# A change to a kernel

A Trainium2 kernel in raw Bass. Each change is traced through the code before it is run; then its result is given, and at the end why.

## The inputs

From the reference program:

~~~python
kernel_name = 'mk_flamingo_gated_d2_seqx_r4_d7c4d1'
~~~

The reference program's inputs, by name, type and shape:

~~~text
x: float32 [4, 1024, 256]
ctx_768: float32 [4, 77, 192]
g_xattn: float32 [2]
g_ffn: float32 [2]
L0_xattn_Wq: float32 [256, 256]
L0_xattn_bq: float32 [256]
L0_xattn_Wk: float32 [192, 256]
L0_xattn_bk: float32 [256]
L0_xattn_Wv: float32 [192, 256]
L0_xattn_bv: float32 [256]
L0_ffn_gate_w: float32 [8, 256]
L0_ffn_w1: float32 [8, 512, 256]
L0_ffn_w2: float32 [8, 256, 512]
L0_ffn_w3: float32 [8, 512, 256]
L1_xattn_Wq: float32 [256, 1024]
L1_xattn_Wk: float32 [192, 1024]
L1_xattn_Wv: float32 [192, 1024]
L1_xattn_Wo: float32 [1024, 256]
L1_xattn_bo: float32 [256]
L1_ffn_gate_w: float32 [8, 256]
L1_ffn_w_gate: float32 [8, 1024, 256]
L1_ffn_w_up: float32 [8, 1024, 256]
L1_ffn_w_down: float32 [8, 256, 1024]
~~~

## The kernel

This version passes the check below. Parts that the changes do not touch are left out, as marked.

~~~python
from contextlib import ExitStack
import concourse.bass as bass
from concourse import mybir
F32 = mybir.dt.float32
F16 = mybir.dt.float16
BF16 = mybir.dt.bfloat16
I32 = mybir.dt.int32
U32 = mybir.dt.uint32
ALU = mybir.AluOpType
ACT = mybir.ActivationFunctionType
AX = mybir.AxisListType
P = 128
B, S, D = 4, 1024, 256
LK, DC = 77, 192
NKEY = B * LK
T = B * S // P
KD = D // P
E = 8
F0 = 512
F1 = 1024
# ... lines 21 to 33 stand in the diff
DUMP = 3 * P
NB0 = (2 * B * S + E * (BR - 1)) // BR
W0E = 2 * KD * F0 + (F0 // P) * D
def wait(e, sem, value):
    if not isinstance(value, int) or value > 0:
        e.wait_ge(sem, value)
class Chain:
    def __init__(self, engine, sem, turn, steps):
        self.engine, self.sem, self.base, self.steps, self.n = engine, sem, turn * steps, steps, 0
# ... lines 43 to 48 left out
def pipeline(e, n, depth, work, unroll=2, straight=False):
    def step(j, phase):
        for lag, fn in work:
# ... lines 52 to 61 left out
    if turns:
        with e.Fori(0, turns) as u:
            for c in range(unroll):
# ... lines 65 to 70 stand in the diff
    return pe.matmul(o, ll, rh, start=False, stop=stop)
def least(a, limit):
    return min(a, limit) if isinstance(a, int) else a
def in_order(e, steps, order, n, straight=False):
    pipeline(e, n, max(lag for _, lag in order) + 1, [(lag, steps[name]) for name, lag in order], straight=straight)
# ... lines 76 to 79 left out
def program(nc, a, out, tab, n0_rows, x1_rows, n_rows):
    ctx = ExitStack()
    with ctx:
        def sb(name, shape, dt=F32, on=ctx, side=None):
            return on.enter_context(nc.sbuf_tensor(name, shape, dt, side=side))
        def ps(name, shape, dt=F32, on=ctx):
            return on.enter_context(nc.psum_tensor(name, shape, dt))
        def sem(name):
            return ctx.enter_context(nc.semaphore(name))
        X = sb("X", [P, T, D])
        ident = sb("ident", [P, P])
        th = sb("th", [P, 4])
# ... lines 92 to 96 left out
        Wh = sb("Wh", [P, E * W0E], F16, l0)
        Wl = sb("Wl", [P, E * W0E], F16, l0)
        blkrow = sb("blkrow", [P, NB0], I32, l0)
        blkw = sb("blkw", [P, NB0], I32, l0)
        a0 = ExitStack()
        stage = sb("stage", [P, 2, W0E], F32, a0)
        ctxT = stage[:, 0, 0:2 * NKEY].rearrange("p (k n) -> p k n", k=2)
# ... lines 104 to 113 stand in the diff
        c0h = sb("c0h", [1, NKEY], F16, a0)
# ... lines 115 to 122 stand in the diff
        reg8 = sb("reg8", [P, E], F32, a0)
        thr = sb("thr", [P, E, B * S // BR], F32, a0)
# ... lines 125 to 132 left out
        xc = sb("xc", [P, 2, GT, D], F32, a0)
        xth = sb("xth", [P, 2, KD, GT * P], F16, a0)
# ... lines 135 to 142 stand in the diff
        top = sb("top", [P, T, E], F32, a0)
        ix = sb("ix", [P, GT, E], U32, a0)
# ... lines 145 to 160 left out
        gap = sb("gap", [P, 2, GT], F32, a0)
        gape = sb("gape", [P, 2, GT], F32, a0)
        share = sb("share", [P, GT], F32, a0)
        pa = ExitStack()
        psT = ps("psT", [P, KD, GT * P], F32, pa)
        psS = ps("psS", [P, 512], F32, pa)
        psP = ps("psP", [P, GT * P], F32, pa)
        psO = ps("psO", [P, GT, D], F32, pa)
        psL = ps("psL", [P, 512], F32, pa)
# ... lines 170 to 173 left out
        s_w2 = sem("s_w2")
        s_setpe = sem("s_setpe")
        s_setdve = sem("s_setdve")
        s_setact = sem("s_setact")
        s_pc = sem("s_pc")
# ... lines 179 to 188 stand in the diff
        s_xn = [sem(f"s_xn{n}") for n in range(2)]
        s_xt = [sem(f"s_xt{n}") for n in range(2)]
# ... lines 191 to 194 left out
        s_sub = sem("s_sub")
        s_exp = sem("s_exp")
        s_cf = sem("s_cf")
        s_pt = sem("s_pt")
# ... lines 199 to 212 left out
        s_keep = sem("s_keep")
        s_gap = sem("s_gap")
# ... lines 215 to 232 stand in the diff
        fill = spare[:, 0:2 * NTAB].bitcast(I32).rearrange("p (i c) -> p i c", c=2)
        zeros = spare[:, 2 * NTAB:2 * NTAB + D]
        zeros3 = zeros.unsqueeze(1).to_broadcast([P, DUMP // P, D])
        n0v = n0_rows[0:B * S, :].rearrange("(t p) d -> p t d", p=P)
        x1v = x1_rows[0:B * S, :].rearrange("(t p) d -> p t d", p=P)
        with nc.Block() as block:
            @block.sync
            def _(sp):
                sp.dma_start(ctxT[:, 0, :], a["ctxT"][0:P, :]).then_inc(s_w, 16)
                sp.dma_start(ctxT[0:DC - P, 1, :], a["ctxT"][P:DC, :]).then_inc(s_w, 16)
                sp.dma_start(wk[:, 0, :], a["wk0"][0:P, :]).then_inc(s_w, 16)
                sp.dma_start(wk[0:DC - P, 1, :], a["wk0"][P:DC, :]).then_inc(s_w, 16)
                sp.dma_start(X[:, 0:GT, :], xv[:, 0:GT, :]).then_inc(s_x[0], 16)
                sp.dma_start(wv[:, 0, :], a["wv0"][0:P, :]).then_inc(s_w2, 16)
                sp.dma_start(wv[0:DC - P, 1, :], a["wv0"][P:DC, :]).then_inc(s_w2, 16)
                sp.dma_start(bvs[:], a["bv0"]).then_inc(s_w2, 16)
                for g in range(1, NG):
                    sp.dma_start(X[:, GT * g:GT * g + GT, :], xv[:, GT * g:GT * g + GT, :]).then_inc(s_x[g], 16)
# ... lines 251 to 258 stand in the diff
                    sp.wait_ge(s_xn[1], GT * g + GT)
                    sp.dma_start(n0v[:, tiles, :], xc[:, g % 2, :, :]).then_inc(s_n0[g % 2], 16)
                    sp.dma_start(x1v[:, tiles, :], X[:, tiles, :]).then_inc(s_keep, 16)
                load_weights(0, 0)
                sp.wait_ge(s_pc, 10)
                sp.dma_start(tab.rearrange("(p i) c -> p (i c)", p=P), fill.rearrange("p i c -> p (i c)")).then_inc(s_tab, 16)
                for rows in (n0_rows, x1_rows):
                    sp.dma_start(rows[B * S:B * S + DUMP, :].rearrange("(n p) d -> p n d", p=P), zeros3).then_inc(s_tab, 16)
# ... lines 267 to 273 left out
            W2_ALL = 9 * 16
            @block.gpsimd
            def _(pool):
                ch = Chain(pool, s_pc, 0, 9)
# ... lines 278 to 284 stand in the diff
                ch(pool.affine_select(out=trib[:], in_=onesb[:], compare_op=ALU.is_gt, fill=0.0,
# ... lines 286 to 299 left out
                pool.memset(zeros, 0.0).then_inc(s_pc, 1)
                def rstd_of(n):
                    def run(g, par):
                        pool.wait_ge(s_mv[n], GT * g + GT)
                        wait(pool, s_xn[n], GT * (g - 1))
                        pool.tensor_scalar(rstd[n][:, par, :], mv[n][:, par, :, 1], EPS, None, ALU.add).then_inc(s_rstd[n], 1)
# ... lines 306 to 315 stand in the diff
                    if g == 0:
                        pool.wait_ge(s_tab, 16 * 3)
                    for k in range(GT):
                        for c in range(2):
# ... lines 320 to 326 stand in the diff
            @block.scalar
            def _(act):
                act.dma_start(wqT, a["wqT0"].rearrange("(k p) d -> p k d", p=P)).then_inc(s_w2, 16)
                act.dma_start(bks[:], a["bk0"]).then_inc(s_w2, 16)
                act.dma_start(bqs[:], a["bq0"]).then_inc(s_w2, 16)
# ... lines 332 to 347 stand in the diff
                        if n == 0:
# ... lines 349 to 353 left out
                        for i in range(GT):
                            dst = xa[:, i, :] if n == 0 else xc[:, par, i, :]
# ... lines 356 to 361 stand in the diff
                        act.wait_ge(s_xt[0], KD * g + k + 1)
                        act.activation(xth[:, par, k, :], psT[:, k, :], ACT.Copy, scale=SX).then_inc(s_xh[0], 1)
                def high_out(g, par):
                    wait(act, s_lg, g - 1)
# ... lines 366 to 380 stand in the diff
                    act.activation(gape[:, par, :], gap[:, par, :], ACT.Exp).then_inc(s_gape, 1)
                def probs_high(g, par):
                    wait(act, s_av, g)
                    act.wait_ge(s_pt, g + 1)
                    act.activation(pth[:], psP[0:LK, :], ACT.Copy, scale=SP).then_inc(s_pth, 1)
# ... lines 386 to 394 stand in the diff
            def _(pe):
                pe.wait_ge(s_w, 4 * 16)
                for m in range(KD):
                    pe.matmul(psT[:, m, 0:NKEY], wk[:, 0, m * P:(m + 1) * P], ctxT[:, 0, :], start=True, stop=False)
                    pe.matmul(psT[:, m, 0:NKEY], wk[0:DC - P, 1, m * P:(m + 1) * P], ctxT[0:DC - P, 1, :],
                              start=False, stop=True).then_inc(s_setpe, 1)
                pe.wait_ge(s_w2, W2_ALL)
                pe.wait_ge(s_pc, 9)
                pe.wait_ge(s_setact, 2)
                for m in range(KD):
# ... lines 405 to 407 left out
                    last.then_inc(s_setpe, 1)
                for k in range(KD):
                    last = pe.matmul(psL[0:1, 0:NKEY], bqs[:, k:k + 1], KT[:, k, :], start=(k == 0), stop=(k == KD - 1))
                last.then_inc(s_setpe, 1)
                freed = (s_xl, s_xh[1])
                def transposes(n):
                    def run(g, par):
                        pe.wait_ge(s_xn[n], GT * g + GT)
                        src = xa[:, :, :] if n == 0 else xc[:, par, :, :]
                        for k in range(KD):
# ... lines 418 to 420 left out
                            begun = before(g, mine, other, PE0_ORDER, NG)
                            if begun > 0:
                                pe.wait_ge(freed[1 - n], KD * (begun - 1) + k + 1)
# ... lines 424 to 443 stand in the diff
                        t = slice(i * P, (i + 1) * P)
                        keys = bass.ds(b * LK, LK)
                        pe.matmul(o, onesh[:], c0h[:, keys], start=True, stop=False)
                        pe.matmul(o, onesh[:], c0l[:, keys], start=False, stop=False)
                        for k in range(KD):
# ... lines 449 to 454 stand in the diff
                    for i in range(GT):
                        last = pe.transpose(psP[0:LK, i * P:(i + 1) * P], pr[:, par, i, :], ident[:])
                    last.then_inc(s_pt, 1)
                def attend(g, par):
                    pe.wait_ge(s_ptl, g + 1)
                    wait(pe, s_res, GT * g)
                    if g == 0:
                        pe.wait_ge(s_setdve, KD + 1 + B)
# ... lines 463 to 467 left out
                def logits(g, par):
# ... lines 469 to 476 left out
                def ranks(g, par):
# ... lines 478 to 486 left out
                Vh2 = Vh[:, :, :].rearrange("p b d -> p (b d)")
                Vl2 = Vl[:, :, :].rearrange("p b d -> p (b d)")
                steps = dict(transposes_in=transposes(0), transposes_out=transposes(1), scores=scores,
                             transpose_probs=transpose_probs, attend=attend, logits=logits, ranks=ranks)
# ... lines 491 to 503 stand in the diff
                            dve.wait_ge(s_x[g], 16)
                        else:
                            dve.wait_ge(s_res, GT * g + GT)
                        rows = X[:, bass.ds(GT * g, GT), :]
                        for i in range(GT):
                            dve.bn_stats(st[n][:, i, :], rows[:, i, :]).then_inc(s_st[n], 1)
# ... lines 510 to 513 left out
                def shift_of(n):
                    def run(g, par):
                        dve.wait_ge(s_rstd[n], 3 * g + 2)
# ... lines 517 to 522 stand in the diff
                        dve.scalar_tensor_tensor(xtl[:, par, k, :], psT[:, k, :], SX, xth[:, par, k, :],
                                                 ALU.mult, ALU.subtract).then_inc(s_xl, 1)
                scores4 = psS[:, 0:GT * LK].rearrange("p (i k) -> p i k", i=GT)
# ... lines 526 to 561 stand in the diff
                        last = dve.max(top[:, GT * g + i, :], psL[:, i * E:(i + 1) * E])
                    last.then_inc(s_cho, 1)
                def top_experts(g, par):
                    dve.wait_ge(s_cho, 4 * g + 1)
                    for i in range(GT):
                        last = dve.max_index(ix[:, i, :], top[:, GT * g + i, :], psL[:, i * E:(i + 1) * E])
                    last.then_inc(s_cho, 1)
                def top_floats(g, par):
                    dve.wait_ge(s_cho, 4 * g + 2)
                    dve.tensor_copy(ixf[:], ix[:]).then_inc(s_cho, 1)
                def one_hot(g, par):
# ... lines 573 to 577 left out
                def chosen(g, par):
# ... lines 579 to 581 left out
                    dve.tensor_tensor(both[:], pick[:, 0, tiles, :], pick[:, 1, tiles, :], ALU.add).then_inc(s_both, 1)
                def add_base(g, par):
                    tiles = slice(GT * g, GT * g + GT)
                    dve.wait_ge(s_rk, g + 1)
                    dve.tensor_tensor(rank[:, tiles, :], psR[:, 0:GT * E].rearrange("p (i e) -> p i e", i=GT),
                                      base[:].unsqueeze(1).to_broadcast([P, GT, E]), ALU.add).then_inc(s_row, 1)
                    dve.wait_ge(s_row, 4 * g + 1)
                    dve.tensor_tensor(base[:], base[:], psR[:, GT * E:GT * E + E], ALU.add).then_inc(s_row, 1)
                def own_ranks(g, par):
# ... lines 591 to 595 left out
                def own_rows(g, par):
                    dve.wait_ge(s_row, 4 * g + 3)
                    wait(dve, s_slot, g)
                    dve.tensor_reduce(slotf[:], prod[:], AX.X, ALU.add).then_inc(s_row, 1)
                def place(g, par):
# ... lines 601 to 603 left out
                def gap_of(g, par):
                    dve.wait_ge(s_cho, 4 * g + 1)
                    tiles = slice(GT * g, GT * g + GT)
                    dve.tensor_tensor(gap[:, par, :], top[:, tiles, 1], top[:, tiles, 0], ALU.subtract).then_inc(s_gap, 1)
                def share_sum(g, par):
                    dve.wait_ge(s_gape, g + 1)
                    dve.tensor_scalar(share[:], gape[:, par, :], 1.0, None, ALU.add).then_inc(s_wt, 1)
                def share_of(g, par):
                    dve.wait_ge(s_wt, 4 * g + 1)
                    dve.reciprocal(share[:], share[:]).then_inc(s_wt, 1)
                def weight_first(g, par):
                    dve.wait_ge(s_wt, 4 * g + 2)
                    dve.tensor_scalar(tokf[:, GT * g:GT * g + GT, 0, 1], share[:], th[:, 2:3], 1.0 / (SH * SW),
                                      ALU.mult, ALU.mult).then_inc(s_wt, 1)
                def weight_second(g, par):
                    tiles = slice(GT * g, GT * g + GT)
                    dve.wait_ge(s_wt, 4 * g + 3)
                    dve.tensor_tensor(tokf[:, tiles, 1, 1], gape[:, par, :], tokf[:, tiles, 0, 1], ALU.mult).then_inc(s_wt, 1)
                tokf = tokw[:].rearrange("p t c n -> p (t c n)").bitcast(F32).rearrange("p (t c n) -> p t c n", t=T, c=2)
                def values_low(g, par):
                    for b in range(B if g == 0 else 0):
# ... lines 625 to 636 stand in the diff
                ch(dve.tensor_tensor(cnt[:], base[:], reg8[:], ALU.subtract))
                ch(dve.tensor_tensor(more[:], cnt[:].unsqueeze(2).to_broadcast([P, E, B * S // BR]), thr[:], ALU.is_gt))
                ch(dve.tensor_reduce(nblk[:], more[:], AX.X, ALU.add))
                ch(dve.tensor_tensor(tri8n[:], tri8[:], nblk[:].unsqueeze(1).to_broadcast([P, E, E]), ALU.mult))
                ch(dve.tensor_reduce(cum[:], tri8n[:], AX.X, ALU.add))
                jj = iotaj[:].unsqueeze(2).to_broadcast([P, NB0, E])
# ... lines 643 to 656 left out
        HF = FT // 2
        UP, DOWN = KD * F0, 2 * KD * F0
# ... lines 659 to 669 left out
        H, DH = 16, 64
        HP = H // 2
        SK = 64.0
# ... lines 673 to 678 left out
        PIECES = [("ctx1", "ctxT", NKEY, SK), ("wk1", "wk1", H * DH, SW), ("wv1", "wv1", H * DH, SW),
# ... lines 680 to 718 left out
        with nc.Block() as block:
# ... lines 720 to 744 left out
            def _(pool):
# ... lines 746 to 752 left out
                def add(j, ph):
# ... lines 754 to 763 left out
            def _(pe):
# ... lines 765 to 772 left out
                def up(half):
                    def run(j, par):
# ... lines 775 to 779 left out
                        for psum, off in ((psG, 0), (psU, UP)):
                            for f in range(HF):
                                for k in range(KD):
                                    at = bass.ds(w + (off + k * F0 + (half * HF + f) * P), P)
# ... lines 784 to 787 left out
                def down(j, par):
# ... lines 789 to 792 left out
                    for n in range(NB):
                        rows = slice(n * P, (n + 1) * P)
                        for f in range(FT):
                            at = bass.ds(w + (DOWN + f * D), D)
# ... lines 797 to 801 left out
            def _(act):
# ... lines 803 to 807 left out
                    def run(j, par):
                        act.wait_ge(b_g[half], j + 1)
                        act.activation(sil[:, half, :, :], psG[half][:, :, :], ACT.Silu, scale=1.0 / (SX * SW))\
                           .then_inc(b_sil[half], 1)
                    return run
                def results(j, par):
# ... lines 814 to 816 left out
                    for n in range(NB):
                        last = act.activation(yo[:, par, n, :], psY[par][:, n, :], ACT.Copy,
                                              scale=tabsf[:, bass.ds(j * (2 * NB) + (2 * n + 1), 1)])
                    last.then_inc(b_yo, 1)
                def high_piece(j, par):
# ... lines 822 to 824 left out
                    name, _, _, scale = PIECES[i]
# ... lines 826 to 831 left out
            def _(dve):
# ... lines 833 to 850 left out
                def low_piece(j, par):
# ... lines 852 to 854 left out
                    name, _, _, scale = PIECES[i]
# ... lines 856 to 862 left out
        CK = H * LK
        KM, KR = P // 2, LK - P // 2
        NC = HP + 2
        QK = CK // 4
# ... lines 867 to 899 left out
        def in_v2(m, odd):
            at = ((m % (HP // 2)) * 2 + odd) * KR
            return slice(at, at + KR)
        with nc.Block() as block:
# ... lines 904 to 919 left out
            def _(pe):
                cth, ctl = split1["ctx1"]
                for m in range(HP):
                    for turn, (name, psum) in enumerate((("wk1", psM), ("wv1", psN))):
# ... lines 924 to 926 left out
                        for rows, k in ((P, 0), (DC - P, 1)):
                            at = k * H * DH + m * P
# ... lines 929 to 1102 left out
                def rstd_of(n):
                    def run(t, par):
                        pool.wait_ge(c_mv[n], 2 * t + 2)
                        pool.tensor_scalar(rs1[n][:, par, :], mv1[n][:, par, 1:2], EPS, None, ALU.add).then_inc(c_rs[n], 1)
                        pool.wait_ge(c_rs[n], 2 * t + 1)
                        pool.tensor_tensor(rs1[n][:, par, :], rs1[n][:, par, :], mhalf[:, 0:1], ALU.pow).then_inc(c_rs[n], 1)
                    return run
# ... lines 1110 to 1141 left out
                    def run(t, par):
                        a_, b_ = CH[n]
                        act.wait_ge(c_pt[n], t + 1)
                        wait(act, c_av[n], t)
                        act.activation(pt1[:, a_:b_, 0, :], psP1[n % 2][:, 0:b_ - a_, :], ACT.Copy, scale=SP).then_inc(c_ph, 1)
                    return run
                def exps(half):
                    def run(t, par):
                        act.wait_ge(c_sub[half], t + 1)
                        wait(act, c_pn, t - 1)
                        for q in (2 * half, 2 * half + 1):
                            for i in range(4):
                                h = 4 * q + i
                                ins = act.activation(pr1[:, par, h * LK:(h + 1) * LK], psS1[:, q, i * LK:(i + 1) * LK], ACT.Exp,
                                                     bias=mx1[:, h:h + 1], scale=1.0 / (SX * SM), accum_out=sum1[:, par, h:h + 1])
                        ins.then_inc(c_exp[half], 1)
# ... lines 1158 to 1167 left out
                    def run(t, par):
                        read = (c_xl, c_xe)
                        pe.wait_ge(c_xn[n], t + 1)
                        wait(pe, read[n], t)
                        wait(pe, read[1 - n], before(t, *(("transposes_out", "transposes_in") if n else
                                                          ("transposes_in", "transposes_out")), PE_ORDER, T))
                        for k in range(KD):
                            cols = slice(k * P, (k + 1) * P)
                            last = pe.transpose((psXa, psXr)[n][:, k, :], xn1[n][:, par, cols], ident[:])
                        last.then_inc(c_xt[n], 1)
                    return run
                def scores(half):
                    def run(t, par):
                        pe.wait_ge(c_xl, t + 1)
                        wait(pe, c_exp[half], t)
                        for q in (2 * half, 2 * half + 1):
                            for k in range(KD):
                                at = bass.ds((t // (S // P)) * (KD * CK) + (k * CK + q * QK), QK)
                                last = mm3(pe, psS1[:, q, 0:QK], xh1[:, par, k, :], xl1[:, par, k, :],
                                           M1hf[:, at], M1lf[:, at], k == 0, k == KD - 1)
                        last.then_inc(c_sc[half], 1)
# ... lines 1189 to 1196 left out
                    def run(t, par):
                        pe.wait_ge(c_pn, t + 1)
                        a_, b_ = CH[n]
                        wait(pe, c_pe[(2, 1, 0)[n]], t + 1 if n == 2 else t)
                        for c in range(a_, b_):
                            ins = pe.transpose(psP1[n % 2][:, c - a_, :], pn1[:, par, c * P:(c + 1) * P], ident[:])
                        ins.then_inc(c_pt[n], 1)
                    return run
                def outputs(n):
                    def run(t, par):
                        a_, b_ = CH[n]
                        pe.wait_ge(c_pe[n], t + 1)
                        if n == 0:
                            wait(pe, c_res, t)
                        for c in range(a_, b_):
                            at = (t // (S // P)) * (NC * 2 * D) + c * 2 * D
                            ins = mm3(pe, psO1, pt1[:, c, 0, :], pt1[:, c, 1, :], N1f[:, bass.ds(at, D)],
                                      N1f[:, bass.ds(at + D, D)], c == 0, c == NC - 1)
                        ins.then_inc(c_av[n], 1)
# ... lines 1216 to 1225 left out
                def stats(n):
                    def run(t, par):
                        row = X[:, bass.ds(t, 1), :].rearrange("p t d -> p (t d)")
                        if n == 1:
                            apart(dve, c_res, t + 1)
                        dve.bn_stats(st1[n][:], row).then_inc(c_mv[n], 1)
                    return run
                def moments(n):
                    def run(t, par):
                        apart(dve, c_mv[n], 2 * t + 1)
                        dve.bn_aggr(mv1[n][:, par, :], st1[n][:]).then_inc(c_mv[n], 1)
                    return run
                def normalise(n):
                    def run(t, par):
                        row = X[:, bass.ds(t, 1), :].rearrange("p t d -> p (t d)")
                        dve.wait_ge(c_rs[n], 2 * t + 2)
                        wait(dve, c_xt[n], t - 1)
                        if n == 1 and (not isinstance(t, int) or t >= 2):
                            dve.wait_ge(c_out[par], 32 * (t // 2))
                        dve.tensor_scalar(xn1[n][:, par, :], row, mv1[n][:, par, 0:1], rs1[n][:, par, :],
                                          ALU.subtract, ALU.mult).then_inc(c_xn[n], 1)
                    return run
# ... lines 1248 to 1252 left out
                    def run(t, par):
                        a_, b_ = CH[n]
                        dve.wait_ge(c_ph, 3 * t + n + 1)
                        dve.scalar_tensor_tensor(pt1[:, a_:b_, 1, :], psP1[n % 2][:, 0:b_ - a_, :], SP, pt1[:, a_:b_, 0, :],
                                                 ALU.mult, ALU.subtract).then_inc(c_pe[n], 1)
                    return run
                def largest(half):
                    def run(t, par):
                        dve.wait_ge(c_sc[half], t + 1)
                        wait(dve, c_exp[half], t)
                        dve.tensor_reduce(mx1[:, half * HP:(half + 1) * HP].rearrange("p (q h) -> p q h", q=2),
                                          psS1[:, 2 * half:2 * half + 2, 0:QK].rearrange("p q (h k) -> p q h k", k=LK),
                                          AX.X, ALU.max).then_inc(c_mx[half], 1)
                    return run
                def maxima(half):
                    def run(t, par):
                        m = mx1[:, half * HP:(half + 1) * HP]
                        dve.wait_ge(c_mx[half], t + 1)
                        dve.tensor_scalar(m, m, -1.0 / (SX * SM), None, ALU.mult).then_inc(c_sub[half], 1)
                    return run
                def reciprocals(t, par):
                    dve.wait_ge(c_exp[0], t + 1)
                    dve.wait_ge(c_exp[1], t + 1)
                    dve.reciprocal(sum1[:, par, :], sum1[:, par, :]).then_inc(c_rcp, 1)
# ... lines 1277 to 1365 left out
        WC = W1E // 2 // FT1
# ... lines 1367 to 1502 left out
                    def run(j, ph):
                        half, wp = ph % 2, ph // 2
                        if isinstance(j, int) and j < 2:
                            return
                        if f == 0:
                            act.wait_ge(d_w[half], 16 * (j // 2) + 16)
                            wait(act, d_y, j - 3)
                        at = half * (W1E // 2) + f * WC
                        act.activation(W1h[:, wp, at:at + WC], w1s[:, half, f * WC:(f + 1) * WC], ACT.Copy, scale=SW)\
                           .then_inc(d_wh, 1)
# ... lines 1513 to 1520 left out
                    def run(j, ph):
                        act.wait_ge(d_g, FT1 * j + (f + 1))
                        wait(act, d_hid, 2 * FT1 * j + (2 * f - 3))
                        act.activation(sil1[:, f % 2, :], psG1[f % 2][:], ACT.Silu, scale=1.0 / (SX * SW)).then_inc(d_sil, 1)
# ... lines 1525 to 1538 left out
                def weights_low(f):
                    def run(j, ph):
                        half, wp = ph % 2, ph // 2
                        if isinstance(j, int) and j < 2:
                            return
                        at = half * (W1E // 2) + f * WC
                        dve.wait_ge(d_wh, FT1 * (j - 2) + (f + 1))
                        dve.scalar_tensor_tensor(W1l[:, wp, at:at + WC], w1s[:, half, f * WC:(f + 1) * WC], SW,
                                                 W1h[:, wp, at:at + WC], ALU.mult, ALU.subtract).then_inc(d_wl, 1)
                    return run
# ... lines 1549 to 1614 left out
~~~

## The check

Each version is built for the chip and then run in the instruction-level simulator with its race detector on. The run must end, and the outputs must be finite and agree with the reference within bounds. A version can fail by a data race, a semaphore race, a deadlock, NaN or inf, wrong values, a read of memory that it has not written, or a refusal by the build. The simulator fills memory that was never written with NaN and refuses most reads of bytes that still belong to an earlier tile.

## Change 1, to the kernel above

~~~diff
--- before.py
+++ after.py
@@ -21,13 +21,14 @@
 GT = 4
 NG = T // GT
 EPS = 1e-5
+SC = 64.0
 SX = 256.0
 SW = 256.0
 SM = 64.0
 SV = 64.0
 SP = 256.0
 SH = 16.0
-BR = 128
+BR = 256
 NB = BR // P
 REG = B * S + BR
 NTAB = (E * REG + BR) // P
@@ -65,6 +66,11 @@
                 step(u * unroll + (first + c), (first + c) % unroll)
     for j in range(first + turns * unroll, n + depth - 1):
         step(j, j % unroll)
+def after_first(fn):
+    def run(g, par):
+        if g > 0:
+            fn(g, par)
+    return run
 def mm3(pe, o, lh, ll, rh, rl, first, stop):
     pe.matmul(o, lh, rh, start=first, stop=False)
     pe.matmul(o, lh, rl, start=False, stop=False)
@@ -104,10 +110,15 @@
         wk = stage[:, 0, 1024:1536].rearrange("p (k n) -> p k n", k=2)
         wv = stage[:, 0, 1536:2048].rearrange("p (k n) -> p k n", k=2)
         wqT = stage[:, 0, 2048:2560].rearrange("p (k n) -> p k n", k=2)
+        halves0 = stage[:, 1, 2 * NKEY:].bitcast(F16)
+        ctxs = [halves0[:, n * 2 * NKEY:(n + 1) * 2 * NKEY].rearrange("p (k n) -> p k n", k=2) for n in range(2)]
+        wvs = [halves0[:, 4 * NKEY + n * 2 * D:4 * NKEY + (n + 1) * 2 * D].rearrange("p (k n) -> p k n", k=2) for n in range(2)]
         KT = stage[:, 1, 0:2 * NKEY].rearrange("p (k n) -> p k n", k=2)
         bqs = sb("bqs", [P, KD], F32, a0)
         bks = sb("bks", [P, KD], F32, a0)
         bvs = sb("bvs", [1, D], F32, a0)
+        bvh = sb("bvh", [1, D], F16, a0)
+        bvl = sb("bvl", [1, D], F16, a0)
         gts = sb("gts", [P, KD, E], F32, a0)
         Mh = sb("Mh", [P, KD, NKEY], F16, a0)
         Ml = sb("Ml", [P, KD, NKEY], F16, a0)
@@ -115,8 +126,8 @@
         c0l = sb("c0l", [1, NKEY], F16, a0)
         Vh = sb("Vh", [LK, B, D], F16, a0)
         Vl = sb("Vl", [LK, B, D], F16, a0)
-        ones1 = sb("ones1", [1, P], F32, a0)
         onesh = sb("onesh", [1, P], F16, a0)
+        onesv = sb("onesv", [1, P], F16, a0)
         trib = sb("trib", [P, P], BF16, a0)
         onesb = sb("onesb", [P, P], BF16, a0)
         iota8 = sb("iota8", [P, E], F32, a0)
@@ -135,8 +146,9 @@
         xtl = sb("xtl", [P, 2, KD, GT * P], F16, a0)
         xto = sb("xto", [P, 2, KD, GT * P], F32, a0)
         smax = sb("smax", [P, GT], F32, a0)
+        nmax = sb("nmax", [P, 2, GT], F32, a0)
         pr = sb("pr", [P, 2, GT, LK], F32, a0)
-        ssum = sb("ssum", [P, GT], F32, a0)
+        ssum = sb("ssum", [P, 2, GT], F32, a0)
         cf = sb("cf", [P, 2, GT], F32, a0)
         pth = sb("pth", [LK, GT * P], F16, a0)
         ptl = sb("ptl", [LK, GT * P], F16, a0)
@@ -179,10 +191,10 @@
         out_rows = out.rearrange("b s d -> (b s) d")
         xv = a["x"].rearrange("b (t p) d -> p (b t) d", p=P)
         s_ws = [sem(f"s_ws{n}") for n in range(2)]
-        s_we = sem("s_we")
         s_wh = sem("s_wh")
         s_wl = sem("s_wl")
-        s_wp = sem("s_wp")
+        s_cv = sem("s_cv")
+        s_cvl = sem("s_cvl")
         s_st = [sem(f"s_st{n}") for n in range(2)]
         s_mv = [sem(f"s_mv{n}") for n in range(2)]
         s_rstd = [sem(f"s_rstd{n}") for n in range(2)]
@@ -215,18 +227,17 @@
         s_gape = sem("s_gape")
         s_wt = sem("s_wt")
         HW = W0E // 2
-        PE0_ORDER = [("transposes_in", 1), ("logits", 4), ("transpose_probs", 2), ("transposes_out", 3),
-                     ("attend", 2), ("ranks", 4), ("scores", 1)]
-        ACT0_ORDER = [("normalise_out", 3), ("values_high", 1), ("gap_exp", 4), ("probs_high", 2),
-                      ("normalise_in", 0), ("weights_scale", 2), ("high_out", 3), ("weights_high", 2), ("exps", 1),
-                      ("high_in", 0)]
-        DVE0_ORDER = [("largest", 2), ("subtract", 2), ("weight_second", 5), ("add_base", 5), ("own_ranks", 5),
-                      ("own_rows", 5), ("shift_out", 3), ("values_low", 2), ("stats_in", 0), ("low_in", 1),
-                      ("place", 5), ("top_logits", 4), ("gap", 4), ("top_experts", 4), ("share_sum", 4),
-                      ("top_floats", 4), ("shift_in", 0), ("one_hot", 4), ("probs_low", 2), ("sums", 2),
-                      ("reciprocals", 2), ("chosen", 4), ("factors", 2), ("share", 4), ("weights_low", 3),
-                      ("residual", 2), ("stats_out", 2), ("weight_first", 4)]
-        POOL0_ORDER = [("rstd_out", 3), ("weights_low", 3), ("rstd_in", 0), ("scatter", 5)]
+        PE0_ORDER = [("ranks", 5), ("transpose_probs", 2), ("logits", 4), ("scores", 1), ("transposes_out", 3),
+                     ("attend", 2), ("transposes_in", 0)]
+        ACT0_ORDER = [("normalise_out", 3), ("gap_exp", 4), ("normalise_in", 0), ("high_out", 3), ("exps", 1),
+                      ("values_high", 1), ("weights_high", 2), ("high_in", 0), ("probs_high", 1)]
+        DVE0_ORDER = [("stats_in", 0), ("chosen", 5), ("residual", 3), ("reciprocals", 2), ("stats_out", 3),
+                      ("add_base", 5), ("low_in", 1), ("values_low", 2), ("own_ranks", 5), ("weight_second", 5),
+                      ("own_rows", 5), ("place", 5), ("shift_out", 3), ("weights_low1", 4), ("top_logits", 4),
+                      ("shift_in", 0), ("gap", 4), ("probs_low", 2), ("share_sum", 4), ("top_experts", 4),
+                      ("factors", 2), ("largest", 1), ("share", 4), ("maxima", 1), ("top_floats", 4),
+                      ("weight_first", 4), ("weights_low0", 3), ("one_hot", 4)]
+        POOL0_ORDER = [("rstd_out", 3), ("rstd_in", 0), ("scatter", 5)]
         done = xa[:].rearrange("p i d -> p (i d)")[:, 0:NB0 * E].rearrange("p (j e) -> p j e", e=E)
         done2 = xto[:, 0, :, :].rearrange("p k n -> p (k n)")[:, 0:NB0 * E].rearrange("p (j e) -> p j e", e=E)
         spare = xc[:, 1, :, :].rearrange("p i d -> p (i d)")
@@ -251,8 +262,7 @@
                 def load_weights(g, par):
                     if g == 0:
                         sp.wait_ge(s_setpe, 5 + B)
-                    wait(sp, s_wl, g - 1)
-                    wait(sp, s_wp, g - 1)
+                    wait(sp, s_wl, 2 * (g - 1))
                     sp.dma_start(stage[:, par, :], a["w0"][g]).then_inc(s_ws[par], 16)
                 def store_rows(g):
                     tiles = slice(GT * g, GT * g + GT)
@@ -278,7 +288,7 @@
                 ch(pool.memset(ident[:], 0.0))
                 ch(pool.affine_select(out=ident[:], in_=ident[:], compare_op=ALU.not_equal, fill=1.0,
                                       base=0, pattern=[[-1, P]], channel_multiplier=1))
-                pool.memset(ones1[:], 1.0)
+                pool.memset(onesv[:], SC)
                 pool.memset(onesh[:], 1.0)
                 pool.memset(mhalf[:], -0.5)
                 ch(pool.memset(onesb[:], 1.0))
@@ -306,10 +316,6 @@
                         pool.wait_ge(s_rstd[n], 3 * g + 1)
                         pool.tensor_tensor(rstd[n][:, par, :], rstd[n][:, par, :], mhalf[:], ALU.pow).then_inc(s_rstd[n], 1)
                     return run
-                def weights_low(g, par):
-                    pool.wait_ge(s_wh, g + 1)
-                    pool.tensor_tensor(Wl[:, bass.ds(g * W0E + HW, HW)], stage[:, par, HW:], Wh[:, bass.ds(g * W0E + HW, HW)],
-                                       ALU.subtract).then_inc(s_wp, 1)
                 def scatter(g, par):
                     pool.wait_ge(s_slot, g + 1)
                     pool.wait_ge(s_wt, 4 * g + 4)
@@ -320,7 +326,7 @@
                             pool.indirect_dma_start(tab[:, :], bass.IndirectOffsetOnAxis(slots[:, par, c, k:k + 1], 0),
                                                     tokw[:, GT * g + k, c, :], None, bounds_check=E * REG - 1,
                                                     oob_is_err=True).then_inc(s_sct[par], 16)
-                steps = dict(rstd_out=rstd_of(1), rstd_in=rstd_of(0), weights_low=weights_low, scatter=scatter)
+                steps = dict(rstd_out=rstd_of(1), rstd_in=rstd_of(0), scatter=scatter)
                 in_order(pool, steps, POOL0_ORDER, NG, straight=True)
                 for n in range(2):
                     pool.wait_ge(s_sct[n], 16 * T)
@@ -332,16 +338,6 @@
                 act.dma_start(gts[:], a["gate0"]).then_inc(s_w2, 16)
                 act.dma_start(th[:, 0:2], a["g_xattn"].partition_broadcast(P)).then_inc(s_w2, 16)
                 act.dma_start(th[:, 2:4], a["g_ffn"].partition_broadcast(P)).then_inc(s_w2, 16)
-                act.wait_ge(s_w2, W2_ALL)
-                for m in range(KD):
-                    act.wait_ge(s_setpe, m + 1)
-                    act.activation(KT[:, m, :], psT[:, m, 0:NKEY], ACT.Identity, bias=bks[:, m:m + 1]).then_inc(s_setact, 1)
-                for m in range(KD):
-                    act.wait_ge(s_setpe, 3 + m)
-                    act.activation(Mh[:, m, :], (psS, psP)[m][:, 0:NKEY], ACT.Copy, scale=SM).then_inc(s_setact, 1)
-                act.wait_ge(s_setpe, 5)
-                act.activation(c0h[:], psL[0:1, 0:NKEY], ACT.Copy, scale=SX * SM).then_inc(s_setact, 1)
-                act.activation(th[:], th[:], ACT.Tanh).then_inc(s_setact, 1)
                 def normalise(n):
                     def run(g, par):
                         act.wait_ge(s_rstd[n], 3 * g + 3)
@@ -356,6 +352,21 @@
                             act.activation(dst, X[:, GT * g + i, :], ACT.Identity, bias=shift[n][:, par, i:i + 1],
                                            scale=rstd[n][:, par, i:i + 1]).then_inc(s_xn[n], 1)
                     return run
+                act.wait_ge(s_w2, W2_ALL)
+                for m in range(KD):
+                    act.wait_ge(s_setpe, m + 1)
+                    act.activation(KT[:, m, :], psT[:, m, 0:NKEY], ACT.Identity, bias=bks[:, m:m + 1]).then_inc(s_setact, 1)
+                normalise(0)(0, 0)
+                for k, rows in enumerate((P, DC - P)):
+                    act.activation(ctxs[0][0:rows, k, :], ctxT[0:rows, k, :], ACT.Copy, scale=SC)
+                    act.activation(wvs[0][0:rows, k, :], wv[0:rows, k, :], ACT.Copy, scale=SW)
+                act.activation(bvh[:], bvs[:], ACT.Copy, scale=SW).then_inc(s_cv, 1)
+                for m in range(KD):
+                    act.wait_ge(s_setpe, 3 + m)
+                    act.activation(Mh[:, m, :], (psS, psP)[m][:, 0:NKEY], ACT.Copy, scale=SM).then_inc(s_setact, 1)
+                act.wait_ge(s_setpe, 5)
+                act.activation(c0h[:], psL[0:1, 0:NKEY], ACT.Copy, scale=SX * SM).then_inc(s_setact, 1)
+                act.activation(th[:], th[:], ACT.Tanh).then_inc(s_setact, 1)
                 def high_in(g, par):
                     wait(act, s_sc, g - 1)
                     for k in range(KD):
@@ -366,15 +377,16 @@
                     for k in range(KD):
                         act.wait_ge(s_xt[1], KD * g + k + 1)
                         act.activation(xto[:, par, k, :], psT[:, k, :], ACT.Copy).then_inc(s_xh[1], 1)
-                def weights_scale(g, par):
+                def weights_high(g, par):
                     act.wait_ge(s_ws[par], 16 * (g // 2) + 16)
-                    act.activation(stage[:, par, :], stage[:, par, :], ACT.Copy, scale=SW).then_inc(s_we, 1)
-                def weights_high(g, par):
-                    act.wait_ge(s_we, g + 1)
-                    act.activation(Wh[:, bass.ds(g * W0E, W0E)], stage[:, par, :], ACT.Copy).then_inc(s_wh, 1)
+                    act.activation(Wh[:, bass.ds(g * W0E, W0E)], stage[:, par, :], ACT.Copy, scale=SW).then_inc(s_wh, 1)
                 def exps(g, par):
                     act.wait_ge(s_sub, g + 1)
-                    act.activation(pr[:, par, :, :], pr[:, par, :, :], ACT.Exp, scale=1.0 / (SX * SM)).then_inc(s_exp, 1)
+                    wait(act, s_pt, g - 1)
+                    for i in range(GT):
+                        last = act.activation(pr[:, par, i, :], psS[:, i * LK:(i + 1) * LK], ACT.Exp, bias=nmax[:, par, i:i + 1],
+                                              scale=1.0 / (SX * SM), accum_out=ssum[:, par, i:i + 1])
+                    last.then_inc(s_exp, 1)
                 def gap_exp(g, par):
                     act.wait_ge(s_gap, g + 1)
                     wait(act, s_wt, 4 * (g - 1))
@@ -386,9 +398,9 @@
                 def values_high(g, par):
                     for b in range(B if g == 0 else 0):
                         act.wait_ge(s_setpe, 5 + b // 2 * 2 + 2)
-                        act.activation(Vh[:, b, :], psO[0:LK, b, :], ACT.Copy, scale=SV).then_inc(s_setact, 1)
+                        act.activation(Vh[:, b, :], psO[0:LK, b, :], ACT.Copy, scale=SV / (SC * SW)).then_inc(s_setact, 1)
                 steps = dict(high_in=high_in, high_out=high_out, exps=exps, probs_high=probs_high, weights_high=weights_high,
-                             weights_scale=weights_scale, normalise_in=normalise(0), normalise_out=normalise(1),
+                             normalise_in=after_first(normalise(0)), normalise_out=normalise(1),
                              values_high=values_high, gap_exp=gap_exp)
                 in_order(act, steps, ACT0_ORDER, NG, straight=True)
             @block.tensor
@@ -424,20 +436,21 @@
                             for i in range(GT):
                                 last = pe.transpose(psT[:, k, i * P:(i + 1) * P], src[:, i, k * P:(k + 1) * P], ident[:])
                             last.then_inc(s_xt[n], 1)
-                        if n == 0 and g == 0:
-                            values()
                     return run
                 def values():
                     for b in range(B):
                         o = psO[0:LK, b, :]
-                        pe.matmul(o, ctxT[:, 0, b * LK:(b + 1) * LK], wv[:, 0, :], start=True, stop=False)
-                        pe.matmul(o, ctxT[0:DC - P, 1, b * LK:(b + 1) * LK], wv[0:DC - P, 1, :], start=False, stop=False)
-                        pe.matmul(o, ones1[0:1, 0:LK], bvs[:], start=False, stop=True).then_inc(s_setpe, 1)
+                        keys = slice(b * LK, (b + 1) * LK)
+                        for k, rows in enumerate((P, DC - P)):
+                            mm3(pe, o, ctxs[0][0:rows, k, keys], ctxs[1][0:rows, k, keys], wvs[0][0:rows, k, :], wvs[1][0:rows, k, :],
+                                k == 0, False)
+                        pe.matmul(o, onesv[0:1, 0:LK], bvh[:], start=False, stop=False)
+                        pe.matmul(o, onesv[0:1, 0:LK], bvl[:], start=False, stop=True).then_inc(s_setpe, 1)
                 def scores(g, par):
                     if g == 0:
                         pe.wait_ge(s_setdve, KD + 1)
                     pe.wait_ge(s_xl, KD * g + KD)
-                    wait(pe, s_sub, g)
+                    wait(pe, s_exp, g)
                     b = g // 2
                     for i in range(GT):
                         o = psS[:, i * LK:(i + 1) * LK]
@@ -449,6 +462,9 @@
                             last = mm3(pe, o, xth[:, par, k, t], xtl[:, par, k, t], Mh[:, k, keys], Ml[:, k, keys],
                                        False, k == KD - 1)
                     last.then_inc(s_sc, 1)
+                    if g == 0:
+                        pe.wait_ge(s_cvl, 1)
+                        values()
                 def transpose_probs(g, par):
                     pe.wait_ge(s_exp, g + 1)
                     wait(pe, s_ptl, g)
@@ -491,13 +507,6 @@
                 in_order(pe, steps, PE0_ORDER, NG, straight=True)
             @block.vector
             def _(dve):
-                dve.wait_ge(s_pc, 9)
-                for m in range(KD):
-                    dve.wait_ge(s_setact, 3 + m)
-                    dve.scalar_tensor_tensor(Ml[:, m, :], (psS, psP)[m][:, 0:NKEY], SM, Mh[:, m, :],
-                                             ALU.mult, ALU.subtract).then_inc(s_setdve, 1)
-                dve.wait_ge(s_setact, 5)
-                dve.scalar_tensor_tensor(c0l[:], psL[0:1, 0:NKEY], SX * SM, c0h[:], ALU.mult, ALU.subtract).then_inc(s_setdve, 1)
                 def stats(n):
                     def run(g, par):
                         if n == 0:
@@ -517,6 +526,22 @@
                         dve.scalar_tensor_tensor(shift[n][:, par, :], mv[n][:, par, :, 0], -1.0, rstd[n][:, par, :],
                                                  ALU.mult, ALU.mult).then_inc(s_rstd[n], 1)
                     return run
+                dve.wait_ge(s_pc, 9)
+                stats(0)(0, 0)
+                shift_of(0)(0, 0)
+                dve.wait_ge(s_cv, 1)
+                for k, rows in enumerate((P, DC - P)):
+                    dve.scalar_tensor_tensor(ctxs[1][0:rows, k, :], ctxT[0:rows, k, :], SC, ctxs[0][0:rows, k, :],
+                                             ALU.mult, ALU.subtract)
+                    dve.scalar_tensor_tensor(wvs[1][0:rows, k, :], wv[0:rows, k, :], SW, wvs[0][0:rows, k, :],
+                                             ALU.mult, ALU.subtract)
+                dve.scalar_tensor_tensor(bvl[:], bvs[:], SW, bvh[:], ALU.mult, ALU.subtract).then_inc(s_cvl, 1)
+                for m in range(KD):
+                    dve.wait_ge(s_setact, 3 + m)
+                    dve.scalar_tensor_tensor(Ml[:, m, :], (psS, psP)[m][:, 0:NKEY], SM, Mh[:, m, :],
+                                             ALU.mult, ALU.subtract).then_inc(s_setdve, 1)
+                dve.wait_ge(s_setact, 5)
+                dve.scalar_tensor_tensor(c0l[:], psL[0:1, 0:NKEY], SX * SM, c0h[:], ALU.mult, ALU.subtract).then_inc(s_setdve, 1)
                 def low_in(g, par):
                     for k in range(KD):
                         dve.wait_ge(s_xh[0], KD * g + k + 1)
@@ -526,36 +551,35 @@
                 def largest(g, par):
                     dve.wait_ge(s_sc, g + 1)
                     dve.tensor_reduce(smax[:], scores4, AX.X, ALU.max).then_inc(s_smax, 1)
-                def subtract(g, par):
+                def maxima(g, par):
                     dve.wait_ge(s_smax, g + 1)
-                    wait(dve, s_pt, g - 1)
-                    dve.tensor_tensor(pr[:, par, :, :], scores4, smax[:].unsqueeze(2).to_broadcast([P, GT, LK]),
-                                      ALU.subtract).then_inc(s_sub, 1)
-                def sums(g, par):
+                    wait(dve, s_exp, g - 1)
+                    dve.tensor_scalar(nmax[:, par, :], smax[:], -1.0 / (SX * SM), None, ALU.mult).then_inc(s_sub, 1)
+                def reciprocals(g, par):
                     dve.wait_ge(s_exp, g + 1)
-                    dve.tensor_reduce(ssum[:], pr[:, par, :, :], AX.X, ALU.add).then_inc(s_cf, 1)
-                def reciprocals(g, par):
-                    dve.wait_ge(s_cf, 3 * g + 1)
-                    dve.reciprocal(ssum[:], ssum[:]).then_inc(s_cf, 1)
+                    dve.reciprocal(ssum[:, par, :], ssum[:, par, :]).then_inc(s_cf, 1)
                 def factors(g, par):
-                    dve.wait_ge(s_cf, 3 * g + 2)
+                    dve.wait_ge(s_cf, 2 * g + 1)
                     if g == 0:
                         dve.wait_ge(s_setact, 6)
-                    dve.tensor_scalar(cf[:, par, :], ssum[:], th[:, 0:1], 1.0 / (SP * SV), ALU.mult, ALU.mult).then_inc(s_cf, 1)
+                    dve.tensor_scalar(cf[:, par, :], ssum[:, par, :], th[:, 0:1], 1.0 / (SP * SV), ALU.mult, ALU.mult).then_inc(s_cf, 1)
                 def probs_low(g, par):
                     dve.wait_ge(s_pth, g + 1)
                     dve.scalar_tensor_tensor(ptl[:], psP[0:LK, :], SP, pth[:], ALU.mult, ALU.subtract).then_inc(s_ptl, 1)
                 def residual(g, par):
                     dve.wait_ge(s_av, g + 1)
-                    dve.wait_ge(s_cf, 3 * g + 3)
+                    dve.wait_ge(s_cf, 2 * g + 2)
                     rows = X[:, bass.ds(GT * g, GT), :]
                     for i in range(GT):
                         dve.scalar_tensor_tensor(rows[:, i, :], psO[:, i, :], cf[:, par, i:i + 1], rows[:, i, :],
                                                  ALU.mult, ALU.add).then_inc(s_res, 1)
-                def weights_low(g, par):
-                    dve.wait_ge(s_wh, g + 1)
-                    dve.tensor_tensor(Wl[:, bass.ds(g * W0E, HW)], stage[:, par, 0:HW], Wh[:, bass.ds(g * W0E, HW)],
-                                      ALU.subtract).then_inc(s_wl, 1)
+                def weights_low(half):
+                    def run(g, par):
+                        at = bass.ds(g * W0E + half * HW, HW)
+                        dve.wait_ge(s_wh, g + 1)
+                        dve.scalar_tensor_tensor(Wl[:, at], stage[:, par, half * HW:(half + 1) * HW], SW, Wh[:, at],
+                                                 ALU.mult, ALU.subtract).then_inc(s_wl, 1)
+                    return run
                 def top_logits(g, par):
                     dve.wait_ge(s_lg, g + 1)
                     for i in range(GT):
@@ -625,12 +649,13 @@
                         dve.wait_ge(s_setact, 6 + b // 2 * 2 + 2)
                         dve.scalar_tensor_tensor(Vl[:, b, :], psO[0:LK, b, :], SV, Vh[:, b, :], ALU.mult, ALU.subtract)\
                            .then_inc(s_setdve, 1)
-                steps = dict(values_low=values_low, stats_in=stats(0), stats_out=stats(1), shift_in=shift_of(0), shift_out=shift_of(1),
-                             low_in=low_in, largest=largest, subtract=subtract, sums=sums,
+                steps = dict(values_low=values_low, stats_in=after_first(stats(0)), stats_out=stats(1), shift_in=after_first(shift_of(0)), shift_out=shift_of(1),
+                             low_in=low_in, largest=largest, maxima=maxima,
                              reciprocals=reciprocals, factors=factors, top_logits=top_logits, top_experts=top_experts,
                              top_floats=top_floats, one_hot=one_hot, chosen=chosen, add_base=add_base, own_ranks=own_ranks,
                              own_rows=own_rows, place=place,
-                             probs_low=probs_low, residual=residual, weights_low=weights_low, gap=gap_of,
+                             probs_low=probs_low, residual=residual, gap=gap_of,
+                             weights_low0=weights_low(0), weights_low1=weights_low(1),
                              share_sum=share_sum, share=share_of, weight_first=weight_first, weight_second=weight_second)
                 in_order(dve, steps, DVE0_ORDER, NG, straight=True)
                 ch = Chain(dve, s_blk, 0, 15)
~~~

### Trace

1. Hunks in the diff's order.
- Constants: `SC = 64.0` is new; `BR` goes 128 to 256, moving `NB`, `REG`, `NTAB`, `NB0`.
- `after_first` skips trip 0.
- New views `halves0`, `ctxs`, `wvs` in `stage[:, 1]`; new `bvh`, `bvl`.
- `ones1` becomes `onesv` in F16; new `nmax`; `ssum` gains two parities.
- Semaphores: `s_we`, `s_wp` go; `s_cv`, `s_cvl` come.
- The four order tables are new.
- `load_weights` waits on `s_wl` at `2 * (g - 1)`.
- Pool fills `onesv` with SC and loses `weights_low`.
- ACT: trip 0 of normalise and the fp16 high parts enter the prelude; weight scaling is fused; `exps` reads `psS` with bias and accumulator; `values_high` uses `SV / (SC * SW)`.
- PE: `values` uses split fp16 operands and moves after `scores(0)`; `scores` waits on `s_exp`.
- DVE: trip 0 of stats and shift, low parts, `maxima`, two-step `s_cf`, and two weight halves.

2. Sizes after `BR = 256`. `NB0 = (8192 + 8*255)//256 = 39`, `REG = 4352`, `NTAB = (34816 + 256)//128 = 274`. `spare` holds 4*256 = 1024 words; fill and zeros use 548 + 256 = 804. `thr` shrinks to 16 per expert. The later allocations using `NB` are left out, so no total can be formed there. The visible uses fit.

3. Do the new views fit and stay clear? `W0E = 2*2*512 + 4*256 = 3072`. `KT` takes words 0 to 615 of `stage[:, 1]`. The remaining 2456 words give 4912 halves. `ctxs` uses 4*308 = 1232 and `wvs` 1024, ending at 2256. They fit, disjoint from `KT`. `load_weights(0, 0)` waits for `s_setpe` at 9, after all four values groups (1,2 K; 3,4 M; 5 c0; 6 to 9 values). Later loads follow on the same queue, so parity 1 is overwritten only after PE has read the views.

4. Who writes the views before PE reads? ACT waits `s_w2` in full and `s_setpe >= 1`; PE waited `s_w` at 64 before that matmul, which covers `ctxT`. ACT's last copy, `bvh`, raises `s_cv`; the Trainium skill's PSUM page says the ScalarE and VectorE queues are strict FIFO. DVE waits `s_cv`, writes the low parts and raises `s_cvl`; PE waits it before `values()`. Rows 0 to 63 alone are used for k = 1 on both sides. `onesv` is set by Pool before chained steps that PE awaits through `s_pc` at 9. Covered.

5. Can the preludes lock? DVE runs `stats(0)(0, 0)`, Pool's `rstd_in(0)` supplies two of the three `s_rstd` counts, DVE `shift_of` supplies the third, then ACT normalises. ACT's `KT` copies precede that and let PE form M. ACT raises `s_cv`, then converts M; DVE follows. PE step 0 does `transposes_in(0)`, ACT `high_in(0)`. At step 1 DVE `low_in(0)` feeds `scores(0)`, then `values()` with `s_cvl` already raised. ACT `probs_high(0)` at its step 1 comes after `high_in(1)` and needs `transpose_probs(0)` from PE step 2, which needs only `exps(0)`. No cycle appears in the printed lines.

6. Softmax rotation. `scores(g)` waits `s_exp >= g`; ACT reads of `psS` follow `s_sub`, which follows `s_smax`, so DVE has left that bank. For g = 2, `exps` waits `s_pt >= 1`, meaning `transpose_probs(0)` finished with `pr` parity 0. `nmax` parity 0 is rewritten at g = 2 after `s_exp >= 1`. `ssum` parity 0 is read by `factors(0)` at DVE step 2, ahead of `maxima(2)` at step 3, whose `s_sub` gates `exps(2)`. The bias `-max/(SX*SM)` matches the scale. `s_cf` gets two per trip: waits of `2g+1` and `2g+2` match.

7. Weight halves. In one step `weights_low1` has lag 4 and `weights_low0` lag 3, so the increments run low0(0), low1(0), low0(1), low1(1). For g = 2, `s_wl >= 2` means both halves of expert 0 are done; for g = 7, 12 covers experts 0 to 5. The multiply by SW in the low part matches `scale=SW` in the high part.

8. Banks of `psO`: 4*256 fp32 are two banks. `values_high` waits 7 for b = 0, 1 and 9 for b = 2, 3, so PE is in the other bank. `values_low` waits `s_setact` 8 and 10 (six setup counts first). `attend` waits `s_setdve` at 7. Ordering holds.

9. Scales of the values. PE multiplies context scaled by SC with `wv` scaled by SW; the bias row is SC times SW*bv. So `psO` holds V*64*256 = 16384*V. ACT writes `Vh` with `scale=SV / (SC * SW)`, giving 64*V. Does DVE use the same scale? The context line of the diff reads `dve.scalar_tensor_tensor(Vl[:, b, :], psO[0:LK, b, :], SV, Vh[:, b, :], ALU.mult, ALU.subtract)`. The factor is still plain SV. Thus `Vl` = 64*16384*V − 64*V = about 1,048,512*V, instead of a rounding remainder.

10. `Vl` is F16, whose largest finite value is 65504. Any |V| above about 0.0625 overflows to inf. V sums 192 products and a bias, so values near one are expected over 77*4*256 entries. `Vl2` is named beside `Vh2` for the PE steps; the matmul lines of `attend` are left out, but the wait for all B low parts shows that it consumes them. Infinite operands against probabilities, some with zero or negative low parts, give inf or NaN in `psO`, then through `residual` into X.

11. Forecast: waits, slots and banks close in the printed lines. The unchanged SV in `values_low` is certain on every schedule, and fp16 overflow makes it non-finite rather than merely wrong. Finite wrong values would need unusually small V or a saturating cast.

Verdict before the run: it produces NaN or inf (chance of passing: 3 in 100).

### Result

The version produced NaN or inf.

~~~text
NonfiniteError: Vl has 18719 nonfinite elements, 94.9624594155844%
~~~

## Trying a fix

Step 9 found this fault and step 10 its overflow. The message's `Vl`, with 18719 nonfinite elements or 94.96 percent, is the F16 tile that `values_low` writes with the plain `SV` factor. The repair must give that line the factor `SV / (SC * SW)` used in `values_high`; no other printed low part differs from its high part.

~~~diff
--- before.py
+++ after.py
@@ -648,5 +648,5 @@
                     for b in range(B if g == 0 else 0):
                         dve.wait_ge(s_setact, 6 + b // 2 * 2 + 2)
-                        dve.scalar_tensor_tensor(Vl[:, b, :], psO[0:LK, b, :], SV, Vh[:, b, :], ALU.mult, ALU.subtract)\
+                        dve.scalar_tensor_tensor(Vl[:, b, :], psO[0:LK, b, :], SV / (SC * SW), Vh[:, b, :], ALU.mult, ALU.subtract)\
                            .then_inc(s_setdve, 1)
                 steps = dict(values_low=values_low, stats_in=after_first(stats(0)), stats_out=stats(1), shift_in=after_first(shift_of(0)), shift_out=shift_of(1),
~~~

With the same factor on both sides, `Vl` becomes the rounding remainder of `Vh`, far inside the fp16 range. The patch moves no wait, count or address. What remains is a second fault that the stop at `Vl` hid: the rotation of the softmax buffers, the new orders, or the later blocks under `BR = 256`, whose lines are partly left out. The printed counts close, so a pass is likely. Chance of passing: 85 in 100.

The patched version passed the check.

The run confirms that the factor in `values_low` was the whole of what stopped the check; the second fault that the forecast allowed for did not show. The patched version was not run on a chip. The patch cures the fault: `Vl` again holds a remainder. It gives up no overlap and no part of the change, adds no wait, and the printed lines show no other place to mend.

## Why change 1 failed

The high part and the low part of one product in PSUM have to be formed with the same factor. The rule comes from the code: the low line subtracts what the high line stored. Before the change plain `SV` was right in both, because unscaled `ctxT`, `wv` and `ones1` left V itself in `psO`. A chip would be harmed too, since the code computes the wrong remainder on any machine.

The trace in hindsight. The forecast was right, and for the real cause. Step 9 decided it by comparing the factor of `psO` with both readers, and step 10 took the result past the F16 range; both hold when recounted. The result settles the doubt left in step 11 about unusually small V or a saturating cast. Step 10's path through `attend` into X rested on left-out matmul lines; the error is reported at `Vl` itself, so that path was not needed. Step 2 left a space total unformed, and step 5 closed its cycle check on the printed lines alone. The patched version passed, which supports both.

To carry over. When scale factors are folded into the operands of a product whose PSUM result is split into F16 high and low parts, check that the high line and the subtracting low line apply one and the same factor to that product, and that the folded factors are taken out there or by a later reader.
